# A change to a kernel

A Trainium2 kernel in raw Bass. Each change is traced through the code before it is run; then its result is given, and at the end why.

## The inputs

From the reference program:

~~~python
kernel_name = 'mk_hybrid_d1_jaxref_r8_098fc5'
~~~

The reference program's inputs, by name, type and shape:

~~~text
L0_attn_a_x: float32 [2, 1024, 128]
L0_attn_a_w_in: float32 [384, 128]
L0_attn_a_kernel_offsets: float32 [16, 16]
L0_attn_a_kernel_amplitudes: float32 [16, 16]
L0_attn_a_kernel_sharpness: float32 [16, 16]
L0_attn_b_W_in: float32 [128, 772]
L0_attn_b_conv_w: float32 [4, 512]
L0_attn_b_conv_b: float32 [512]
L0_attn_b_dt_bias: float32 [4]
L0_attn_b_A_log: float32 [4]
L0_attn_b_D: float32 [4]
L0_attn_b_norm_w: float32 [256]
L0_attn_b_W_out: float32 [256, 128]
L0_ffn_router_w: float32 [64, 128]
L0_ffn_correction_bias: float32 [64]
L0_ffn_up_w: float32 [64, 128, 64]
L0_ffn_down_w: float32 [64, 64, 128]
L0_ffn_shared_up_w: float32 [128, 256]
L0_ffn_shared_down_w: float32 [256, 128]
~~~

## The kernel

This version passes the check below. Parts that the changes do not touch are left out, as marked.

~~~python
import math
import struct
from contextlib import ExitStack
import concourse.bass as bass
from concourse import mybir
ALU = mybir.AluOpType
ACT = mybir.ActivationFunctionType
AX_X = mybir.AxisListType.X
F32 = mybir.dt.float32
BF16 = mybir.dt.bfloat16
F16 = mybir.dt.float16
F32R = mybir.dt.float32r
P = 128
D = 128
T = 2048
NT = T // P
BANK = 512
NQ = T // BANK
QT = BANK // P
LN_EPS = 1e-5
class Chain:
    def __init__(self, eng, sem, base=0):
        self.eng, self.sem, self.base, self.n = eng, sem, base, 0
# ... lines 24 to 27 left out
    def sync(self):
        self.eng.wait_ge(self.sem, self.base + self.n)
# ... lines 30 to 36 left out
    def sb(self, name, shape, dt=F32, ctx=None):
        return (ctx or self.ctx).enter_context(self.nc.sbuf_tensor(name, shape, dt))
# ... lines 39 to 50 left out
def allot_constants(m):
    m.ident = m.sb("ident", [P, P])
    m.identb = m.sb("identb", [P, P], BF16)
    m.flip_sum = m.sb("flip_sum", [P, 64], F16)
    m.pick = m.sb("pick", [P, 4, 9])
    m.upto = m.sb("upto", [P, P])
    m.after = m.sb("after", [P, P])
# ... lines 58 to 69 left out
def constants_turn(m, pool):
    nc = m.nc
    for t in (m.identb, m.flip_sum, m.pick):
# ... lines 73 to 76 left out
    pool_select(m, m.flip_sum[:], [[1, 64]], -63, ALU.not_equal, 1.0, 1).then_inc(m.turn_made, 1)
    pool.wait_ge(m.turn_made, 6)
    pool_select(m, m.flip_sum[:], [[1, 64]], -127, ALU.not_equal, 1.0, 1).then_inc(m.turn_made, 1)
# ... lines 80 to 86 left out
class LayerNorm:
    def __init__(self, m, tag, xn, xnT, bank):
        self.m, self.xn, self.xnT, self.bank = m, xn, xnT, bank
# ... lines 90 to 128 left out
    def tensor_quarter(self, pe, q):
# ... lines 130 to 132 left out
        for k in range(QT):
            last = self.m.nc.tensor.transpose(self.bank(q)[:, k * P:(k + 1) * P],
                                              self.xn[:, QT * q + k, :], self.m.ident[:])
        last.then_inc(self.turned, 1)
E_ALL = 64
# ... lines 138 to 149 left out
QH = NQ // HALVES
# ... lines 151 to 153 left out
HID_SLOTS = 4
# ... lines 155 to 164 left out
def weave(main, side):
    side = iter(side)
    due = next(side, None)
    for k, _ in enumerate(main):
        while due is not None and due <= k + 1:
            due = next(side, None)
    while due is not None:
# ... lines 172 to 196 left out
class Router:
# ... lines 198 to 201 left out
    def load(self, eng, router_w, correction_bias):
        eng.dma_start(self.rw[:], router_w).then_inc(self.rw_in, 16)
        eng.dma_start(self.cbias[:], correction_bias.rearrange("(a e) -> a e", a=1).broadcast_to([P, E_ALL])
                      ).then_inc(self.cbias_in, 16)
class FfnHead:
    def __init__(self, m, tag, b, tiles, router, xh, xl, c_rows, banks, plan, entry=None, spare=False):
# ... lines 208 to 211 left out
        self.before = None
# ... lines 213 to 220 left out
    def enter(self, eng, key):
        if key in self.entry:
            eng.wait_ge(*self.entry[key])
# ... lines 224 to 228 left out
    def tensor_program(self, pe):
        m, nc, t, at, router = self.m, self.m.nc, self.t, self.plan, self.router
        for j in range(QH):
            yield at.turn[j]
            pe.wait_ge(self.norm.norm, QT * (j + 1))
            self.enter(pe, "turn")
            for k in range(QT):
                last = nc.tensor.transpose(self.turn_bank[j][:, k * P:(k + 1) * P], t.xn[:, QT * j + k, :], m.ident[:])
            last.then_inc(self.turned, 1)
        for k in range(HT // 2):
            yield at.logits[k]
            if k == 0:
                pe.wait_ge(self.xnT_ready, QH)
                if self.before is None:
# ... lines 243 to 246 left out
            for tile in (2 * k, 2 * k + 1):
                last = nc.tensor.matmul(self.logit_bank[:, tile * E_ALL:(tile + 1) * E_ALL],
                                        t.xnT[:, tile * P:(tile + 1) * P], router.rwT[:], start=True, stop=True)
        last.then_inc(self.logits_ready, 1)
        yield at.newton + 8
        pe.wait_ge(self.rc_ready, 1)
        for k in range(QT):
            last = nc.tensor.transpose(self.c_bank[:, k * P:(k + 1) * P], t.rc[:, k, :, :].rearrange("p a e -> p (a e)"),
                                       m.ident[:])
        last.then_inc(self.rcT_done, 1)
    def scalar_program(self, a):
        nc, t, at = self.m.nc, self.t, self.plan
        yield at.var
        self.norm.scalar_root(a)
        yield at.score
# ... lines 262 to 270 left out
        yield at.root
        a.wait_ge(self.c_ready, 1)
        nc.scalar.activation(t.root, t.masked, ACT.Sqrt).then_inc(self.root_ready, 1)
    def pool_program(self, pool):
        if not self.spare:
            return
        nc, t, at = self.m.nc, self.t, self.plan
        for j in range(QH):
            yield at.turn[j]
            cols = slice(j * BANK, (j + 1) * BANK)
# ... lines 281 to 285 left out
    def vector_program(self, v):
        nc, t, at, router = self.m.nc, self.t, self.plan, self.router
        tt, ts = nc.vector.tensor_tensor, nc.vector.tensor_scalar
        yield at.var
        self.enter(v, "var")
        self.norm.vector_variance(v, 0)
        yield at.rows[0]
# ... lines 293 to 295 left out
        yield at.rows[1]
        self.norm.vector_rows(v, self.b * HT + QT, QT)
        for j in range(QH):
            cols = slice(j * BANK, (j + 1) * BANK)
            yield at.turn[j]
# ... lines 301 to 304 left out
            if not self.spare:
                yield at.turn[j] + 1
# ... lines 307 to 310 left out
        yield at.logits[0]
        if self.before is None:
# ... lines 313 to 316 left out
        place = at.route
        def more():
            nonlocal place
            place += at.every
# ... lines 321 to 323 left out
        if self.before is None:
# ... lines 325 to 386 left out
        place = at.newton
# ... lines 388 to 401 left out
        yield at.newton + 9
# ... lines 403 to 415 left out
def moe_ffn(m, tag, router_w, correction_bias, c_rows, first_done=False, out=None):
    nc = m.nc
    with ExitStack() as stage:
        m.stage = stage
        def sb(name, shape, dt=F32):
            return m.sb(f"{tag}_{name}", shape, dt, stage)
# ... lines 422 to 434 left out
        tiles = HeadTiles(sb, sb("xn", [P, HT, D])[:], sb("xnT", [D, TH])[:], [four[:, k, :, :] for k in range(4)])
# ... lines 436 to 464 left out
        def pe_units(pe):
            def up(unit):
                n, cols = unit.n, slice(unit.j * BANK, (unit.j + 1) * BANK)
# ... lines 468 to 471 left out
                for k, (w, x) in enumerate(((m.wu_h, xh[unit.b]), (m.wu_h, xl[unit.b]), (m.wu_l, xh[unit.b]))):
                    last = nc.tensor.matmul(hid[:, n % HID_SLOTS, :], w[:, unit.pp, :], x[:, cols],
                                            start=(k == 0), stop=(k == 2))
                last.then_inc(u.up_done, 1)
            def down(unit):
# ... lines 477 to 480 left out
                for k, (w, x) in enumerate(((m.wd_h, act_h), (m.wd_h, act_l), (m.wd_l, act_h))):
                    last = nc.tensor.matmul(acc[:, unit.j, :], w[:, unit.pp, :], x[:, s, :],
                                            start=(unit.pp == 0 and k == 0), stop=(unit.pp == NPAIRS - 1 and k == 2),
                                            skip_group_check=True)
                last.then_inc(u.down_done, 1)
# ... lines 486 to 493 left out
        def pe_tail(pe):
            for q in range(NQ):
                yield tail_place(q) + 4
                pe.wait_ge(u.outT_ready, q + 1)
                for k in range(QT):
                    last = nc.tensor.transpose(misc[:, q % QH, k * P:(k + 1) * P], outT[:, q % QH, k * P:(k + 1) * P],
                                               m.ident[:])
                last.then_inc(u.out_turned, 1)
# ... lines 502 to 530 left out
        def dve_units(v):
            for unit in map(Unit, range(ALL_UNITS)):
# ... lines 533 to 536 left out
                if k is None:
# ... lines 538 to 545 left out
        def dve_tail(v):
            for q in range(NQ):
# ... lines 548 to 551 left out
                if out is None:
# ... lines 553 to 555 left out
            if out is None:
                v.wait_ge(u.stats_taken, NT)
        def stage_program(head, units, tail, eng):
            def side():
                yield from head(heads[1], eng)
                yield from tail(eng)
            if heads[0]:
                run(head(heads[0], eng))
            weave(units(eng), side())
        with nc.Block() as block:
            @block.sync
            def _(sp):
# ... lines 568 to 574 left out
                if out is None:
# ... lines 576 to 591 left out
HD = D // HEADS
KERNELS = 16
BATCH = 2
L = T // BATCH
LT = L // P
G4 = 4
HEAD_GROUPS = HEADS // G4
ITERS = BATCH * HEAD_GROUPS
PIECES = 3
TERMS = ((0, 1), (0, 2), (0, 0), (1, 0), (2, 0), (1, 1))
QK_ROWS = len(TERMS) * HD
HALF = P // 2
MAX_W = 2 * L - P
COL_W = 2 * L - HALF
CHUNKS = 4
CW = COL_W // CHUNKS
STEPS = 2 * LT
ALL_STEPS = STEPS * ITERS
SLOTS = 3
OUT_COLS = G4 * (HD + 1)
# ... lines 612 to 615 left out
MAXIMA = G4 * LT // 2
# ... lines 617 to 621 left out
def step_columns(s, u):
    lh, mb = s // LT, LT - 1 - s % LT
    return lh * BANK - mb * P - u * HALF + L - HALF
class Pair:
    def __init__(self, n):
        self.n, self.phase, p = n, n // PHASE_PAIRS, n % PHASE_PAIRS
        self.it, self.lh = self.phase // 2, self.phase % 2
        self.b, self.g = self.it % BATCH, self.it // BATCH
        self.hp, self.lbq, self.mh = p // 8, p % 8 // 2, p % 2
        self.lb = self.lh * (LT // 2) + self.lbq
        self.last = p == PHASE_PAIRS - 1
def pairs_of_step(S):
    return [n for n in (AHEAD + 2 * S, AHEAD + 2 * S + 1) if n < PHASE_PAIRS * PHASES]
def phase_turned_in(S):
    return S // LT + 1 if S % LT == LT - 2 and S // LT + 1 < PHASES else None
def phase_out_in(S):
    return S // LT - 1 if S % LT == 2 and S >= LT else None
class Slots:
    def __init__(self):
# ... lines 641 to 645 left out
        for S in range(ALL_STEPS):
            pairs = pairs_of_step(S)
            if phase_out_in(S) is not None:
                self.take(("out", phase_out_in(S)), 1)
            for n in pairs[:1]:
                self.take(("pair", n), 2)
            if phase_turned_in(S) is not None:
                self.take(("maxima", phase_turned_in(S)), 1)
            for n in pairs[1:]:
# ... lines 655 to 657 left out
        self.out_bank = self.pairs_over % SLOTS
        self.others = [k for k in range(SLOTS) if k != self.out_bank]
# ... lines 660 to 663 left out
    def out(self, phase):
        at = self.start["out", phase]
        return (self.out_bank, at) if at >= self.pairs_over else (at % SLOTS, at + 1 - SLOTS)
class RowNorm:
    def __init__(self, m, tag, xn, t0, n, first=0):
        self.m, self.xn, self.tiles, self.first = m, xn, range(t0, t0 + n), first
        self.cut = slice(t0, t0 + n)
# ... lines 671 to 709 left out
def attention(m, x, w_in, offsets, amplitudes, sharpness, up_w, down_w, shared_up_w, shared_down_w,
              router_w, correction_bias, c_rows, early):
    nc = m.nc
    with ExitStack() as stage:
        before = ExitStack()
        m.stage = before
        def pre(name, shape, dt=F32):
            return m.sb(f"at_{name}", shape, dt, before)
        def sb(name, shape, dt=F32):
            return m.sb(f"at_{name}", shape, dt, stage)
        def sem(name):
            return m.sem(f"at_{name}")
        kd = nc.dram_tensor("k_parts", [HEADS, QK_ROWS, T], BF16).ap()
        qd = nc.dram_tensor("q_parts", [HEADS, QK_ROWS, T], BF16).ap()
        bias_d = nc.dram_tensor("bias_rows", [2, HEADS, 2 * L], F16).ap()
        bias_lo, bias_hi = (bias_d[k] for k in range(2))
        s1 = m.ps("at_rows", [P, SLOTS, BANK], ctx=stage)
        s2 = m.ps("at_cols", [P, 2, 2, BANK], ctx=stage)
        pv = m.ps("at_pv", [P, BANK], ctx=stage)
        xn, xnT = pre("xn", [P, NT, D]), pre("xnT", [D, T])
        wraw, wT = pre("wraw", [P, 3, D]), pre("wT", [D, 3, D])
        HG = HEADS * KERNELS // P
        off, amp, shp = pre("off", [P, HG]), pre("amp", [P, HG]), pre("shp", [P, HG])
        gau = pre("gau", [P, HG, 2 * L])
        ramp_i = gau[:, 0, :].bitcast(mybir.dt.int32)
        amp_mask, amp_of = pre("amp_mask", [P, HG, 2 * HEADS]), pre("amp_of", [P, HG, 2 * HEADS])
        b_hi, b_lo = pre("b_hi", [P, BANK], F16), pre("b_lo", [P, BANK], F16)
        parts = pre("parts", [P, BATCH, 2, PIECES, L], BF16)
        norms = [RowNorm(m, f"at{b}", xn, b * LT, LT) for b in range(BATCH)]
        before.close()
        allot_weights(m)
        m.x0 = [m.sb(f"x0_{k}", [D, TH], F32R, early) for k in ("high", "low")]
        m.stage = stage
        v_nat = sb("v_nat", [P, NT, D])
        q_st = sb("q_stack", [P, BATCH, 2, 2, BANK], BF16)
        k_st = sb("k_stack", [P, BATCH, 2, L], BF16)
        vst = sb("v_stack", [P, BATCH, LT, G4, 32])
        two_ones, warm = sb("two_ones", [32, P]), sb("warm", [P, 1])
        t_col = sb("table_cols", [P, G4, COL_W], F16)
        t_max = sb("table_max", [P, G4, MAX_W], F16)
        prob = sb("prob", [P, 2, G4, BANK])
        ramp = t_max[:].rearrange("p h n -> p (h n)")[:, 0:4 * L].bitcast(F32)
        rest, whole = prob[:, 0, :, :], prob[:, 1, :, :]
        raw = sb("raw_weights", [P, 2, 2, WCOLS])
        mx = sb("maxima", [P, MAXIMA, 2])
        mtop = sb("mtop", [P, 3, MAXIMA])
        negm = sb("negm", [P, 2, PIECES, HP_MAXIMA], BF16)
        negT = sb("negT", [PIECES * MAXIMA, P], BF16)
        oT = sb("oT", [P, BANK])
        rden = sb("rden", [P, QT, G4])
        onorm = sb("onorm", [P, QT, G4, HD])
        w_loaded, small_loaded = sem("w_loaded"), sem("small_loaded")
        x_in = [sem(f"x_in{q}") for q in range(NQ)]
        turned, xnT_ready = sem("turned"), sem("xnT_ready")
        w_turned, w_ready = sem("w_turned"), sem("w_ready")
        ramp_made, square_ready, gauss_ready = sem("ramp_made"), sem("square_ready"), sem("gauss_ready")
        mask_made, amp_ready, signs = sem("mask_made"), sem("amp_ready"), sem("signs_ready")
        bias_ready, b_hi_ready, b_lo_ready = sem("bias_ready"), sem("b_hi_ready"), sem("b_lo_ready")
        b_hi_out, b_lo_out = sem("b_hi_out"), sem("b_lo_out")
        proj_done, proj_read = sem("proj_done"), sem("proj_read")
        whole_ready, rest_ready = sem("whole_ready"), sem("rest_ready")
        high_first, high_ready = sem("high_first"), sem("high_ready")
        mid_ready, low_ready = sem("mid_ready"), sem("low_ready")
        stored = [sem("parts_out0"), sem("parts_out1")]
        v_done, v_copied = sem("v_done"), sem("v_copied")
        ones_made, ones_in = sem("ones_made"), sem("ones_in")
        vst_preset, v_ready = sem("vst_preset"), sem("v_ready")
        rest_out = sem("parts_out_rest")
        stack_in = [sem("stack_in_even"), sem("stack_in_odd")]
        max_tab_in = [sem(f"max_tab_in{hp}") for hp in range(2)]
        tab_in = [sem(f"tab_in{c}") for c in range(CHUNKS)]
        fills, slots_free = sem("slots_filled"), sem("slots_free")
        m_order, negm_ready = sem("m_order"), sem("negm_ready")
        max_in = [sem("max_in_low"), sem("max_in_high")]
        cols_ready, exp_done, pv_done = sem("cols_ready"), sem("exp_done"), sem("pv_done")
        oT_ready, o_order, x_added = sem("oT_ready"), sem("o_order"), sem("x_added")
        stats_taken = sem("stats_taken")
        raw_in = [sem("raw_in_even"), sem("raw_in_odd")]
        raw_high, raw_low = sem("raw_high"), sem("raw_low")
        slots = Slots()
        router = Router(m, sb, "at")
        tiles = HeadTiles(sb, v_nat[:, 0:HT, :], v_nat[:, HT:NT, :].rearrange("p t d -> p (t d)"),
                          [raw[:, i, j, :].rearrange("p (t e) -> p t e", e=E_ALL) for i in range(2) for j in range(2)])
        free = [s1[:, k, :] for k in slots.others]
        entry = {"var": (stats_taken, LT), "rows": (v_ready, ITERS), "turn": (slots_free, slots.pairs_over),
                 "score": (raw_low, 2 * len(WEIGHT_STEPS))}
        head = FfnHead(m, "f1", 0, tiles, router, m.x0[0][:], m.x0[1][:], c_rows, (free, free[1], free[0]),
                       AMONG_STEPS, entry, spare=True)
        KINDS = 2 * NQ
        STORES = 2 * PIECES
        FIRST_STACK = 16 * 6
        MORE_STACK = 16 * 8
        def stack_count(g):
            return FIRST_STACK + MORE_STACK * g
        def proj_bank(n):
            return s2[:, n % 4 // 2, n % 2, :]
        def v_bank(g):
            return pv[:] if g == 0 else proj_bank(g - 1)
        def part(n, piece):
            q = n // 2
            return parts[:, q // 2, n % 2, piece, q % 2 * BANK:(q % 2 + 1) * BANK]
        def takes(s, c):
            return step_columns(s, 1) < (c + 1) * CW and step_columns(s, 0) + BANK > c * CW
        chunk_ends = [max(s for s in range(STEPS) if takes(s, c)) for c in range(CHUNKS)]
        chunk_starts = [min(s for s in range(STEPS) if takes(s, c)) for c in range(CHUNKS)]
        def store_piece(eng, b, kind, piece, cut, out):
            at = [r for r, term in enumerate(TERMS) if term[1 - kind] == piece]
            step = at[1] - at[0] if len(at) > 1 else 1
            rows = (kd, qd)[kind][:, :, b * L:(b + 1) * L].rearrange("h (d r) l -> (h d) r l", d=HD)
            src = parts[cut, b, kind, piece, :].unsqueeze(1).broadcast_to([cut.stop - cut.start, len(at), L])
            eng.dma_start(rows[cut, at[0]:at[-1] + 1:step, :], src).then_inc(out, 16)
        def store_bias(eng, to, b_rows, out, c):
            eng.dma_start(to[:, c * BANK:(c + 1) * BANK], b_rows[32 * c:32 * c + HEADS, :]).then_inc(out, 16)
        def toeplitz(row, h0, nh, parts, c0, n):
            a = row[h0:h0 + nh, c0:c0 + n]
            return bass.AP(tensor=a.tensor, offset=a.offset, ap=[[1, parts], [2 * L, nh], [1, n]])
        def load_max_tables(eng, g, hp):
            for h in (2 * hp, 2 * hp + 1):
                eng.dma_start(t_max[:, h:h + 1, :],
                              toeplitz(bias_hi, G4 * g + h, 1, P, 0, MAX_W)).then_inc(max_tab_in[hp], 16)
        def load_table(eng, g, c):
            for r, row in ((0, bias_hi), (HALF, bias_lo)):
                eng.dma_start(t_col[r:r + HALF, :, c * CW:(c + 1) * CW],
                              toeplitz(row, G4 * g, G4, HALF, c * CW, CW)).then_inc(tab_in[c], 16)
        def load_q(eng, g, b, lh):
            for j in range(2):
                c0 = b * L + lh * BANK
                eng.dma_start(q_st[HALF * j:HALF * j + QK_ROWS, b, lh, :, :],
                              qd[G4 * g + j:G4 * g + G4:2, :, c0:c0 + BANK].rearrange("h r l -> r h l")
                              ).then_inc(stack_in[b], 16)
        def send_maxima(eng, phase, halves=(0, 1)):
            eng.wait_ge(slots_free, slots.end["maxima", phase])
            b, lh = phase // 2 % 2, phase % 2
            for j in halves:
                r = HALF * j + QK_ROWS
                n = PIECES * HP_MAXIMA
                eng.dma_start(q_st[r:r + PIECES, b, lh, :, :].rearrange("p h (t l) -> p (h t) l", l=P),
                              negT[j * n:(j + 1) * n, :]).then_inc(max_in[lh], 16)
        def load_k(eng, g, b, c0, n):
            for j in range(2):
                eng.dma_start(k_st[HALF * j:HALF * j + QK_ROWS, b, :, c0:c0 + n],
                              kd[G4 * g + j:G4 * g + G4:2, :, b * L + c0:b * L + c0 + n].rearrange("h r l -> r h l")
                              ).then_inc(stack_in[b], 16)
        def load_weights(eng, k):
            up, down = raw[:, k % 2, 0, :], raw[:, k % 2, 1, :]
            if k == 0:
                eng.dma_start(up[:, 0:SHARED * P], shared_up_w).then_inc(raw_in[0], 16)
                eng.dma_start(down[:, 0:SHARED * P].rearrange("p (s d) -> p s d", s=SHARED),
                              shared_down_w.rearrange("(s p) d -> p s d", p=P)).then_inc(raw_in[0], 16)
                return
            e = 2 * WPAIRS * (k - 1)
            eng.dma_start(up.rearrange("p (e i) -> p e i", i=HID),
                          up_w[e:e + 2 * WPAIRS].rearrange("e d i -> d e i")).then_inc(raw_in[k % 2], 16)
            eng.dma_start(down.rearrange("p (n d) -> p n d", d=D),
                          down_w[e:e + 2 * WPAIRS].rearrange("(n a) i d -> (a i) n d", a=2)).then_inc(raw_in[k % 2], 16)
        def weight_cut(k):
            return slice(0, SHARED) if k == 0 else slice(SHARED + WPAIRS * (k - 1), SHARED + WPAIRS * k)
        with nc.Block() as block:
            @block.sync
            def _(sp):
                rows = x.rearrange("b (q t p) d -> (b q) p t d", p=P, t=QT)
                for q in range(NQ):
                    sp.dma_start(m.x[:, QT * q:QT * (q + 1), :], rows[q]).then_inc(x_in[q], 16)
                pieces = list(enumerate((high_ready, mid_ready, low_ready)))
                sp.wait_ge(high_first, 2)
                for piece, ready in pieces:
                    sp.wait_ge(ready, 4 if piece else 2)
                    for kind in range(2):
                        store_piece(sp, 0, kind, piece, slice(0, G4 * HD), stored[0])
                    if piece == 0:
                        sp.wait_ge(b_hi_ready, 1)
                        for c in range(2, 4):
                            store_bias(sp, bias_hi, b_hi, b_hi_out, c)
                sp.wait_ge(stored[0], 16 * STORES)
                load_k(sp, 0, 0, 0, L)
                for lh in range(2):
                    load_q(sp, 0, 0, lh)
                router.load(sp, router_w, correction_bias)
                sp.wait_ge(b_lo_ready, 1)
                for c in range(4):
                    store_bias(sp, bias_lo, b_lo, b_lo_out, c)
                for piece, _ in pieces:
                    for kind in range(2):
                        store_piece(sp, 0, kind, piece, slice(G4 * HD, P), rest_out)
                sp.wait_ge(ones_made, 1)
                for j in range(2):
                    r = HALF * j + QK_ROWS
                    sp.dma_start(k_st[r:r + PIECES].rearrange("p b h l -> p (b h l)").bitcast(F32)
                                 .rearrange("p (n c) -> p n c", c=P),
                                 two_ones[0:PIECES, :].unsqueeze(1).broadcast_to([PIECES, BATCH * L // P, P])
# ... lines 900 to 902 left out
                for c in range(CHUNKS):
                    load_table(sp, 0, c)
                for piece, ready in pieces:
                    sp.wait_ge(ready, 8 if piece else 6)
                    for kind in range(2):
                        store_piece(sp, 1, kind, piece, slice(0, P), stored[1])
                send_maxima(sp, 0, (1,))
                sp.wait_ge(stored[1], 16 * STORES)
                load_k(sp, 0, 1, 0, L)
                for lh in range(2):
                    load_q(sp, 0, 1, lh)
                sp.wait_ge(rest_out, 16 * STORES)
                for S in range(ALL_STEPS):
                    it, s = S // STEPS, S % STEPS
                    b, g = it % BATCH, it // BATCH
                    more = g + 1 < HEAD_GROUPS
                    if phase_turned_in(S) is not None:
                        send_maxima(sp, phase_turned_in(S))
# ... lines 921 to 925 left out
                    if more:
                        for p in map(Pair, pairs_of_step(S)):
                            if p.b == 1 and p.lh == 1 and p.lbq == LT // 2 - 1 and p.mh == 1:
                                sp.wait_ge(slots_free, slots.end["pair", p.n])
                                load_max_tables(sp, g + 1, p.hp)
                        if b == 1 and s in chunk_ends:
                            sp.wait_ge(cols_ready, 2 * (S + 1))
                            for c in range(CHUNKS):
                                if chunk_ends[c] == s:
                                    load_table(sp, g + 1, c)
                        if s in (LT - 1, LT + 3, STEPS - 1):
                            sp.wait_ge(cols_ready, 2 * (S + 1))
# ... lines 938 to 945 left out
            def pool_program(pool):
                tt = nc.gpsimd.tensor_tensor
                nc.gpsimd.iota(ramp_i, [[1, 2 * L]], base=1 - L, channel_multiplier=0).then_inc(ramp_made, 1)
# ... lines 949 to 973 left out
                def take_v(it):
                    b, c0 = it % BATCH, it // BATCH * G4 * HD
                    nc.gpsimd.tensor_copy(
                        vst[:, b, :, :, 0:HD],
                        v_nat[:, b * LT:(b + 1) * LT, c0:c0 + G4 * HD].rearrange("p t (h d) -> p t h d", h=G4)
# ... lines 979 to 981 left out
                for it in range(BATCH):
                    take_v(it)
                constants_rest(m, pool)
                def split_weights(k):
# ... lines 986 to 991 left out
                    for a, (high, low) in enumerate(((m.wu_h, m.wu_l), (m.wd_h, m.wd_l))):
# ... lines 993 to 996 left out
                for S in range(ALL_STEPS):
                    if S % STEPS == 0 and S >= STEPS and S // STEPS + 1 < ITERS:
                        pool.wait_ge(pv_done, S)
                        take_v(S // STEPS + 1)
# ... lines 1001 to 1003 left out
            def tensor_program(pe):
                mm = nc.tensor.matmul
                pe.wait_ge(w_loaded, 16)
                pe.wait_ge(m.ident_made, 1)
                for a in range(3):
                    last = nc.tensor.transpose(pv[:, a * P:(a + 1) * P], wraw[:, a, :], m.ident[:])
                last.then_inc(w_turned, 1)
                def turn_rows(q):
                    pe.wait_ge(norms[q // 2].norm, QT * (q % 2 + 1))
                    for k in range(QT):
                        last = nc.tensor.transpose(s1[:, q % 2, k * P:(k + 1) * P], xn[:, QT * q + k, :], m.ident[:])
                    last.then_inc(turned, 1)
                def project(n):
                    pe.wait_ge(xnT_ready, n // 2 + 1)
                    mm(proj_bank(n), wT[:, (0, 2)[n % 2], :], xnT[:, n // 2 * BANK:(n // 2 + 1) * BANK],
                       start=True, stop=True).then_inc(proj_done, 1)
                turn_rows(0)
                turn_rows(1)
                pe.wait_ge(w_ready, 2)
                for n in range(KINDS // 2):
                    project(n)
                pe.wait_ge(amp_ready, 1)
                pe.wait_ge(gauss_ready, HG)
                for g in range(HG):
                    for c in range(4):
                        last = mm(s1[32 * c:32 * (c + 1), 2, :], amp_of[:, g, :], gau[:, g, c * BANK:(c + 1) * BANK],
                                  start=(g == 0), stop=(g == HG - 1))
                last.then_inc(bias_ready, 1)
                turn_rows(2)
                turn_rows(3)
                def second_batch():
                    for n in range(KINDS // 2, KINDS):
                        pe.wait_ge(proj_read, n - 3)
                        project(n)
                    yield
                    for g in range(NQ):
                        if g:
                            pe.wait_ge(high_ready, KINDS // 2 - 2 + g)
                        for k in range(QT):
                            t = g * QT + k
                            last = mm(v_bank(g)[:, k * P:(k + 1) * P], xnT[:, t * P:(t + 1) * P], wT[:, 1, :],
                                      start=True, stop=True)
                            if k % 2 == 1:
                                if k == QT - 1:
                                    last.then_inc(v_done, 1)
                                yield
                def rows_pair(n):
                    p, at = Pair(n), slots.start["pair", n]
                    if n % (2 * PHASE_PAIRS) == 0:
                        pe.wait_ge(stack_in[p.b], stack_count(p.g))
                    for j in range(2):
# ... lines 1055 to 1062 stand in the diff
                    pe.wait_ge(slots_free, at + 1 - SLOTS)
                    slot = s1[:, at % SLOTS, :].bitcast(BF16)
                    nc.tensor.transpose(slot[0:PIECES * MAXIMA, 0:P], negm[:].rearrange("p j a n -> p (j a n)"),
                                        m.identb[:]).then_inc(fills, 1)
                def turn_outputs(phase):
                    bank, freed = slots.out(phase)
                    pe.wait_ge(oT_ready, phase + 1)
                    pe.wait_ge(slots_free, freed)
                    for t in range(QT):
                        last = mm(s1[:, bank, t * OUT_COLS:(t + 1) * OUT_COLS], oT[:, t * P:(t + 1) * P],
                                  m.pick[:].rearrange("p h e -> p (h e)"), start=True, stop=True)
                    last.then_inc(fills, 1)
                def scores(S, hp):
                    it, s = S // STEPS, S % STEPS
                    b, lh, mb = it % BATCH, s // LT, LT - 1 - s % LT
                    if S > 0:
# ... lines 1079 to 1093 stand in the diff
                    if s == 0:
                        pe.wait_ge(v_ready, it + 1)
                    if s % LT == 0 and S > 0:
                        pe.wait_ge(oT_ready, S // LT)
                    for h in range(G4):
                        last = mm(pv[32 * h:32 * h + 32, :], vst[:, it % 2, LT - 1 - s % LT, h, :], prob[:, S % 2, h, :],
                                  start=(s % LT == 0), stop=(s % LT == LT - 1))
                    last.then_inc(pv_done, 1)
                pe.wait_ge(xnT_ready, NQ)
                pe.wait_ge(b_lo_ready, 1)
                more = second_batch()
                next(more)
                for n in range(AHEAD):
                    rows_pair(n)
                    if n:
                        next(more, None)
                    if n + 1 == TURN_FIRST_AFTER:
                        pe.wait_ge(m.turn_made, TURN_MADE)
                        turn_maxima(0)
                for _ in more:
                    pass
                pe.wait_ge(v_copied, NQ)
                pe.wait_ge(high_ready, KINDS - 2)
                pe.wait_ge(ones_in, 32)
                for S in range(ALL_STEPS):
                    it, s = S // STEPS, S % STEPS
                    pairs = pairs_of_step(S)
                    if phase_out_in(S) is not None:
                        turn_outputs(phase_out_in(S))
                    for n in pairs[:1]:
# ... lines 1124 to 1148 stand in the diff
                products(ALL_STEPS - 1)
                turn_outputs(PHASES - 1)
            def scalar_program(a):
                act = nc.scalar.activation
                for t, src in ((off, offsets), (shp, sharpness), (amp, amplitudes)):
                    a.dma_start(t[:], src.rearrange("(g h) k -> (h k) g", g=HG),
                                allow_slow_non_contiguous=True).then_inc(small_loaded, 16)
                a.dma_start(wraw[:], w_in.rearrange("(a e) d -> e a d", a=3)).then_inc(w_loaded, 16)
                def square(g):
                    act(gau[:, g, :], ramp[:], ACT.Square, bias=off[:, g:g + 1]).then_inc(square_ready, 1)
                def gaussian(g):
                    a.wait_ge(square_ready, g + 1)
                    act(gau[:, g, :], gau[:, g, :], ACT.Exp, scale=shp[:, g:g + 1]).then_inc(gauss_ready, 1)
                def high_part(n):
                    a.wait_ge(proj_done, n + 1)
                    nc.scalar.copy(part(n, 0), proj_bank(n)).then_inc(high_ready, 1)
                norms[0].scalar_root(a)
                a.wait_ge(signs, 3)
                square(0)
                a.wait_ge(w_turned, 1)
                nc.scalar.copy(wT[:, 0:2, :].rearrange("p a d -> p (a d)"), pv[:, 0:2 * D]).then_inc(w_ready, 1)
                nc.scalar.mul(wT[:, 2, :], pv[:, 2 * D:3 * D], 1.0 / math.sqrt(HD)).then_inc(w_ready, 1)
                square(1)
                for g in range(HG):
                    gaussian(g)
                    high_part(2 + g)
                a.wait_ge(bias_ready, 1)
                nc.scalar.copy(b_hi[:], s1[:, 2, :]).then_inc(b_hi_ready, 1)
                a.wait_ge(b_hi_ready, 1)
                for c in range(2):
                    store_bias(a, bias_hi, b_hi, b_hi_out, c)
                norms[1].scalar_root(a)
                a.wait_ge(b_hi_out, 64)
                for hp in range(2):
                    load_max_tables(a, 0, hp)
# ... lines 1184 to 1193 left out
                def take_outputs(phase):
                    a.wait_ge(pv_done, LT * (phase + 1))
                    if phase:
                        a.wait_ge(fills, slots.end["out", phase - 1])
                    nc.scalar.copy(oT[:], pv[:]).then_inc(oT_ready, 1)
                for S in range(ALL_STEPS):
                    if S % LT == 1 and S > 1:
                        take_outputs(S // LT - 1)
                    for hp in range(2):
                        a.wait_ge(cols_ready, 2 * S + hp + 1)
                        if S >= 2:
                            a.wait_ge(pv_done, S - 1)
                        act(prob[:, S % 2, 2 * hp:2 * hp + 2, :], s2[:, hp, :, :], ACT.Exp).then_inc(exp_done, 1)
                    yield
                take_outputs(PHASES - 1)
            def vector_program(v):
# ... lines 1210 to 1220 left out
                def rows_turned(q):
                    v.wait_ge(turned, q + 1)
                    nc.vector.tensor_copy(xnT[:, q * BANK:(q + 1) * BANK], s1[:, q % 2, :]).then_inc(xnT_ready, 1)
# ... lines 1224 to 1241 left out
                tt(b_lo[:], s1[:, 2, :], b_hi[:], ALU.subtract).then_inc(b_lo_ready, 1)
# ... lines 1243 to 1248 left out
                def pair_maxima(n):
                    p, at = Pair(n), slots.start["pair", n]
                    if p.b == 0 and p.lh == 0 and p.lbq == 0 and p.mh == 0:
                        v.wait_ge(max_tab_in[p.hp], 32 * (p.g + 1))
                    c = p.lb * P - p.mh * BANK + L - BANK
                    for j in range(2):
                        slot = s1[:, (at + j) % SLOTS, :]
                        v.wait_ge(fills, at + j + 1)
                        nc.vector.tensor_tensor_reduce(
                            out=slot, in0=slot, in1=t_max[:, 2 * p.hp + j, c:c + BANK][:, ::-1], scale=1.0,
                            scalar=-3.0e38, op0=ALU.add, op1=ALU.max,
                            accum_out=mx[:, j * HP_MAXIMA + p.hp * LT // 2 + p.lbq, p.mh:p.mh + 1]).then_inc(slots_free, 1)
                    if p.last:
                        negate_maxima(p.phase, slots.end["pair", n])
                def negate_maxima(phase, freed):
                    v.wait_ge(slots_free, freed)
                    def piece(k):
# ... lines 1266 to 1269 left out
                    ch.link(ts(piece(0), top(0), -1.0, None, ALU.mult))
                    ch.link(stt(out=top(1), in0=top(0), scalar=-1.0, in1=piece(0), op0=ALU.mult, op1=ALU.subtract))
                    ch.link(nc.vector.tensor_copy(piece(1), top(1)))
                    ch.link(tt(top(2), top(1), piece(1), ALU.subtract))
                    nc.vector.tensor_copy(piece(2), top(2)).then_inc(negm_ready, 1)
                def copy_maxima(phase):
                    v.wait_ge(fills, slots.end["maxima", phase])
                    if phase:
                        v.wait_ge(max_in[(phase - 1) % 2], 32 * ((phase - 1) // 2 + 1))
                    slot = s1[:, slots.start["maxima", phase] % SLOTS, :].bitcast(BF16)
                    nc.vector.tensor_copy(negT[:], slot[0:PIECES * MAXIMA, 0:P]).then_inc(slots_free, 1)
                def add_outputs(phase):
                    it, lh = phase // 2, phase % 2
                    c0, t0 = it // BATCH * G4 * HD, it % BATCH * LT + lh * QT
                    t4 = s1[:, slots.out(phase)[0], 0:QT * OUT_COLS].rearrange("p (t h e) -> p t h e", t=QT, h=G4)
                    v.wait_ge(fills, slots.end["out", phase])
# ... lines 1286 to 1289 left out
                    tt(onorm[:], t4[:, :, :, 0:HD], rden[:].unsqueeze(3).broadcast_to([P, QT, G4, HD]),
                       ALU.mult).then_inc(slots_free, 1)
                    v.wait_ge(slots_free, slots.end["out", phase])
                    rows = m.x[:, t0:t0 + QT, c0:c0 + G4 * HD]
                    tt(rows, rows, onorm[:].rearrange("p t h e -> p t (h e)"), ALU.add).then_inc(x_added, 1)
                    if it >= ITERS - BATCH:
# ... lines 1296 to 1302 left out
                for S in range(ALL_STEPS):
                    pairs = pairs_of_step(S)
                    if phase_out_in(S) is not None:
                        add_outputs(phase_out_in(S))
                    for n in pairs[:1]:
                        pair_maxima(n)
                    if phase_turned_in(S) is not None:
                        copy_maxima(phase_turned_in(S))
                    for n in pairs[1:]:
# ... lines 1312 to 1329 left out
SH = 4
# ... lines 1331 to 1338 left out
def mamba(m, W_in, conv_w, conv_b, dt_bias, A_log, Dskip, norm_w, W_out):
    nc = m.nc
    with ExitStack() as stage:
        m.stage = stage
        def sb(name, shape, dt=F32):
            return m.sb(f"ss_{name}", shape, dt, stage)
# ... lines 1345 to 1378 left out
        cols_turned, cols_ready = sem("cols_turned"), sem("cols_ready")
# ... lines 1380 to 1402 left out
        with nc.Block() as block:
# ... lines 1404 to 1417 left out
            def _(pe):
                mm = nc.tensor.matmul
# ... lines 1420 to 1426 left out
                for n in range(NU):
# ... lines 1428 to 1432 left out
                    mm(ps[:, 2 + n % 2, :], wx[:, blk, :], xnT[:, q * BANK:(q + 1) * BANK],
# ... lines 1434 to 1436 left out
                    mm(ps[:, 4 + n % 2, 0:ZD], xnT[:, n * P:(n + 1) * P], wzd[:],
                       start=True, stop=True).then_inc(zd_done, 1)
                pe.wait_ge(dec_ready, 1)
                for k, mask in enumerate((m.upto, m.after, m.ones)):
                    last = mm(ps[:, 6, k * NT * SH:(k + 1) * NT * SH], mask[:],
                              dec[:].rearrange("p t h -> p (t h)"), start=True, stop=True)
                last.then_inc(sums_done, 1)
                pe.wait_ge(expo_ready, 1)
                with pe.Fori(0, SEQ_CHUNKS) as i:
                    for b in range(SEQS):
# ... lines 1447 to 1449 left out
                        for k in range(3):
                            last = nc.tensor.transpose(ps[:, pb + 1, k * P:(k + 1) * P], xch[:, b, k, :], m.ident[:])
                        last.then_inc(tok_done, 1)
                        pe.wait_ge(H_ready, n + (b + 1))
                        mm(ps[:, pb + 2, 0:P], xch[:, b, 2, :], xch[:, b, 3, :], start=True, stop=True).then_inc(gt_done, 1)
                        pe.wait_ge(R_ready, n + (b + 1))
                        mm(ps[:, pb, :], m.after[:], R[:, b, :, :].rearrange("p h i -> p (h i)"),
                           start=True, stop=True).then_inc(seg_done, 1)
                    for b in range(SEQS):
# ... lines 1459 to 1461 left out
                        mm(ps[:, pb + 2, P:P + INNER], xch[:, b, 3, :], H[:, b, :, :].rearrange("p h c -> p (h c)"),
# ... lines 1463 to 1465 left out
                        for h in range(SH):
                            a = h // 2
                            last = mm(ps[:, pb + 3, h * P:(h + 1) * P], M[:, b, h, :],
                                      dtx[:, b, 2 * a:2 * a + 2, :].rearrange("p h c -> p (h c)"), start=True, stop=True)
                        last.then_inc(intra_done, 1)
                        pe.wait_ge(wxx_ready, n + (b + 1))
                        pe.wait_ge(btok_ready, n + (b + 1))
                        mm(ps[:, pb, 0:INNER], btok[:, b, :], wxx[:, b, :, :].rearrange("p h c -> p (h c)"),
# ... lines 1474 to 1477 left out
                for g in range(NT // 2 + 1):
                    if g < NT // 2:
                        if g >= 2:
                            pe.wait_ge(yT_ready, g - 1)
                        for j in range(2):
                            for c in range(2):
                                last = nc.tensor.transpose(ps[:, g % 2, (2 * j + c) * P:(2 * j + c + 1) * P],
                                                           yg[:, 2 * g + j, c * P:(c + 1) * P], m.ident[:])
                        last.then_inc(yT_done, 1)
                    if g >= 1:
# ... lines 1488 to 1491 left out
                        for j in range(2):
                            for c in range(2):
                                last = mm(ps[:, 2 + f % 2, j * P:(j + 1) * P], ygT[:, f % 2, j, c, :], wout[:, c, :],
                                          start=(c == 0), stop=(c == 1))
                        last.then_inc(out_done, 1)
            @block.scalar
            def _(a):
# ... lines 1499 to 1503 left out
                nc.scalar.copy(cols[:], ps[:, 7, 0:NV]).then_inc(cols_ready, 1)
                for q in range(2, NQ):
                    ln.scalar_quarter(a, q)
                a.wait_ge(cols_ready, 1)
                a.wait_ge(padded, 1)
                for n in range(NU):
                    q, blk = n // CB, n % CB
                    s, c0 = q // 2, (q % 2) * BANK
                    a.wait_ge(conv_done, n + 1)
                    act(xc[:, blk, s, c0:c0 + BANK], ps[:, 2 + n % 2, :], ACT.Identity,
                        bias=cbias[:, blk:blk + 1], scale=tap[:, CONV - 1, blk:blk + 1]).then_inc(raw_ready, 1)
                    if s:
                        a.wait_ge(conv_ready, n - 2 * CB + 1 if c0 else CB * (SEQ // BANK - 1) + blk + 1)
                    nc.scalar.copy(raw[:, blk, CONV - 1 + c0:CONV - 1 + c0 + BANK],
# ... lines 1518 to 1528 left out
                for n in range(NU):
                    q, blk = n // CB, n % CB
                    s, c0 = q // 2, (q % 2) * BANK
                    a.wait_ge(conv_ready, n + 1)
                    act(xc[:, blk, s, c0:c0 + BANK], xc[:, blk, s, c0:c0 + BANK], ACT.Silu).then_inc(silu_ready, 1)
# ... lines 1534 to 1538 left out
                def square(i, b):
                    n = SEQS * i
                    t = bass.ds(i + b * SEQ_CHUNKS, 1)
# ... lines 1542 to 1545 left out
                def body(i, first=False, final=False):
# ... lines 1547 to 1550 left out
                    for b in range(SEQS):
                        if not final:
                            a.wait_ge(inter_done, n + (b + 1))
                            nc.scalar.copy(xch[:, b, :, :], xc[:, :, b, bass.ds(P * i + P, P)]).then_inc(chunk_ready, 1)
# ... lines 1555 to 1573 left out
            def _(pool):
# ... lines 1575 to 1617 left out
                for b in range(SEQS):
                    make_R(b, slice(b * SEQ_CHUNKS, b * SEQ_CHUNKS + 1))
                def body(i, more):
                    n = SEQS * i
                    for b in range(SEQS):
                        t = bass.ds(i + b * SEQ_CHUNKS, 1)
# ... lines 1624 to 1627 left out
                        if more:
                            pool.wait_ge(seg_done, n + (b + 1))
                            make_R(b, bass.ds(i + (b * SEQ_CHUNKS + 1), 1))
                    for b in range(SEQS):
                        t = bass.ds(i + b * SEQ_CHUNKS, 1)
# ... lines 1633 to 1643 left out
            def _(v):
# ... lines 1645 to 1647 left out
                v.wait_ge(cols_ready, 1)
                for n in range(NU):
                    q, blk = n // CB, n % CB
                    s, c0 = q // 2, (q % 2) * BANK
                    v.wait_ge(raw_ready, n + 1)
                    v.wait_ge(conv_read, n + 1)
                    out = xc[:, blk, s, c0:c0 + BANK]
                    for k in range(CONV - 1):
                        ins = stt(out=out, in0=raw[:, blk, c0 + k:c0 + k + BANK], scalar=tap[:, k, blk:blk + 1],
# ... lines 1657 to 1670 left out
                with v.Fori(0, SEQ_CHUNKS) as i:
# ... lines 1672 to 1674 left out
                    for b in range(SEQS):
                        t = bass.ds(i + b * SEQ_CHUNKS, 1)
# ... lines 1677 to 1694 left out
                    for b in range(SEQS):
                        t = bass.ds(i + b * SEQ_CHUNKS, 1)
# ... lines 1697 to 1752 left out
def kernel(**inputs):
# ... lines 1754 to 1763 left out
    for i, (shape, dtype) in enumerate(_OUTS):
# ... lines 1765 to 1769 left out
~~~

## The check

Each version is built for the chip and then run in the instruction-level simulator with its race detector on. The run must end, and the outputs must be finite and agree with the reference within bounds. A version can fail by a data race, a semaphore race, a deadlock, NaN or inf, wrong values, a read of memory that it has not written, or a refusal by the build. The simulator fills memory that was never written with NaN and refuses most reads of bytes that still belong to an earlier tile.

## Change 1, to the kernel above

~~~diff
--- before.py
+++ after.py
@@ -1055,8 +1055,12 @@
                         r = slice(HALF * j, HALF * j + QK_ROWS)
                         if at + j >= SLOTS:
                             pe.wait_ge(slots_free, at + j + 1 - SLOTS)
-                        mm(s1[:, (at + j) % SLOTS, :], q_st[r, p.b, p.lh, p.hp, p.lbq * P:(p.lbq + 1) * P],
-                           k_st[r, p.b, p.hp, p.mh * BANK:(p.mh + 1) * BANK], start=True, stop=True).then_inc(fills, 1)
+                        for c in range(2):
+                            q0 = p.lbq * P + c * HALF
+                            last = mm(s1[c * HALF:(c + 1) * HALF, (at + j) % SLOTS, :],
+                                      q_st[r, p.b, p.lh, p.hp, q0:q0 + HALF],
+                                      k_st[r, p.b, p.hp, p.mh * BANK:(p.mh + 1) * BANK], start=True, stop=True)
+                        last.then_inc(fills, 1)
                 def turn_maxima(phase):
                     at = slots.start["maxima", phase]
                     pe.wait_ge(negm_ready, phase + 1)
@@ -1079,15 +1083,20 @@
                         pe.wait_ge(exp_done, 2 * (S - 1) + hp + 1)
                     for j in range(2):
                         r = slice(HALF * j, HALF * j + QK_ROWS + PIECES)
-                        mm(s2[:, hp, j, :], k_st[r, b, hp, mb * P:(mb + 1) * P],
-                           q_st[r, b, lh, hp, :], start=True, stop=False)
-                def biases(S, hp):
-                    for j in range(2):
+                        for u in range(2):
+                            k0 = mb * P + u * HALF
+                            mm(s2[u * HALF:(u + 1) * HALF, hp, j, :], k_st[r, b, hp, k0:k0 + HALF],
+                               q_st[r, b, lh, hp, :], start=True, stop=False)
+                def biases(S, hp, second):
+                    for r in range(2):
+                        j = 1 - r if second else r
+                        half = slice(HALF * r, HALF * (r + 1))
                         for u in range(2):
                             c = step_columns(S % STEPS, u)
-                            last = mm(s2[u * HALF:(u + 1) * HALF, hp, j, :], m.flip_sum[:],
-                                      t_col[:, 2 * hp + j, c:c + BANK], start=False, stop=True)
-                    last.then_inc(cols_ready, 1)
+                            last = mm(s2[u * HALF:(u + 1) * HALF, hp, j, :], m.flip_sum[half, :],
+                                      t_col[half, 2 * hp + j, c:c + BANK], start=False, stop=second)
+                    if second:
+                        last.then_inc(cols_ready, 1)
                 def products(S):
                     it, s = S // STEPS, S % STEPS
                     pe.wait_ge(exp_done, 2 * S + 2)
@@ -1124,25 +1133,19 @@
                         rows_pair(n)
                     if s % LT == 0:
                         pe.wait_ge(max_in[s // LT], 32 * (it + 1))
-                    if pairs:
+                    for hp in range(2):
+                        scores(S, hp)
+                    if phase_turned_in(S) is not None:
+                        turn_maxima(phase_turned_in(S))
+                    if it % BATCH == 0:
+                        for c in range(CHUNKS):
+                            if chunk_starts[c] == s:
+                                pe.wait_ge(tab_in[c], 32 * (it // BATCH + 1))
+                    for second in (False, True):
                         for hp in range(2):
-                            scores(S, hp)
-                        if phase_turned_in(S) is not None:
-                            turn_maxima(phase_turned_in(S))
-                        if it % BATCH == 0:
-                            for c in range(CHUNKS):
-                                if chunk_starts[c] == s:
-                                    pe.wait_ge(tab_in[c], 32 * (it // BATCH + 1))
-                        for hp in range(2):
-                            biases(S, hp)
-                        for n in pairs[1:]:
-                            rows_pair(n)
-                    else:
-                        for hp in range(2):
-                            scores(S, hp)
-                            biases(S, hp)
-                            if hp == 0 and phase_turned_in(S) is not None:
-                                turn_maxima(phase_turned_in(S))
+                            biases(S, hp, second)
+                    for n in pairs[1:]:
+                        rows_pair(n)
                     if S > 0:
                         products(S - 1)
                     yield
~~~

### Trace

1. The diff, hunk by hunk.
- `rows_pair`: one matmul into bank `s1[:, (at + j) % SLOTS, :]` becomes two, one per 64-partition half. The `fills` increment sits on the second.
- `scores`: one matmul into `s2[:, hp, j, :]` becomes two halves `u`, with `start=True, stop=False`.
- `biases`: the 128-row contraction of `m.flip_sum` with `t_col` becomes two 64-row contractions in two passes (`second`). `cols_ready` is incremented in the second pass only.
- Step loop: the `if pairs / else` split is replaced by a single order. `turn_maxima` and the `tab_in` waits now stand there for every step.

2. Sizes. `pick` is `[P, 4, 9]` and `OUT_COLS = G4 * (HD + 1)`, so the 9 is HD + 1. HD is then 8 and HEADS 16. `QK_ROWS` = 6*8 = 48, and 51 with `PIECES`. L = 1024, LT = 8, STEPS = 16, ITERS = 8, ALL_STEPS = 128. Row slices are 0:48 and 64:112 for the pairs, 0:51 and 64:115 for the scores.

3. `rows_pair`, first trip with `lbq` 0: c = 0 takes q columns 0:64 into partitions 0:64, and c = 1 takes columns 64:128 into partitions 64:128. Output row c*64 + i is query `lbq*P + c*64 + i`, the same row as in the unsplit product. With `lbq` 3 the columns are 384:448 and 448:512, inside BANK. Operand starts are 0 or 64 for rows and 0 or 64 for the output, both at legal tile positions; N is 512, one bank.

4. Does the second half's `start=True` harm the first half? The Trainium skill's PSUM page gives the cleared zero region as the bank times the quadrants written. Half 0 is quadrants 0 and 1, half 1 is quadrants 2 and 3. The regions are disjoint.

5. Does `last.then_inc(fills, 1)` cover the c = 0 matmul? The TensorE page states that matmuls start and complete in program order, and that one increment on the last tile is sound. The count remains one per j, so `v.wait_ge(fills, at + j + 1)` is unchanged. Slot reuse across row tiles, for example j = 1 of the next pair entering the slot that j = 0 filled, is held by `pe.wait_ge(slots_free, at + j + 1 - SLOTS)`, which follows the VectorE read.

6. `scores`. At s = 0, mb = 7: `k0` is 896 then 960, so the key columns are 896:960 and 960:1024, inside L. At s = 7, mb = 0: 0:64 and 64:128. At s = 15, mb is again 0 with lh = 1. Row u*64 + i is still key mb*128 + u*64 + i. The wait `exp_done, 2 * (S - 1) + hp + 1` precedes each hp's writes, so ScalarE's earlier read of these two banks has finished.

7. Could the check object to two open accumulation groups in one bank, at different partitions? Bias rows in the passing code open groups at `s1[32 * c:32 * (c + 1), 2, :]` for c = 0..3 with g = 0 and close them only at g = 1, without `skip_group_check`. That is the same pattern in separate quadrants, and the zero-region rule of step 4 makes it right.

8. `biases`, arithmetic. `flip_sum` is filled by selects at -63 and -127: ones where p + n = 63 and p + n = 127. Rows 0:64 therefore hold a 64x64 flip and rows 64:128 hold another. `load_table` writes `bias_hi` to `t_col[0:64]` and `bias_lo` to `t_col[64:128]`. The old K = 128 product is flip*hi + flip*lo, exactly the sum of the two half products. Both operands are F16 and start on the same partition, 0 or 64.

9. Does every (j, half) pair occur once? First pass: r = 0 goes to j = 0, r = 1 to j = 1. Second pass: r = 0 goes to j = 1, r = 1 to j = 0. So j = 0 receives hi then lo, and j = 1 receives lo then hi. The table index `2 * hp + j` and the bank index use the same j. All have `start=False`, after the scores set the bits. The flag `stop=second` falls on the last contribution of each half.

10. Do different row tiles meet in one PSUM bank? This is the hazard the PSUM page names: two TensorE writes from different row tiles into one bank x quadrant at the same time collide. The sixteen bias matmuls in issue order are:
- 0,1: r0 to bank (0,0); 2,3: r1 to (0,1); 4,5: r0 to (1,0); 6,7: r1 to (1,1)
- 8,9: r0 to (0,1); 10,11: r1 to (0,0); 12,13: r0 to (1,1); 14,15: r1 to (1,0)

Bank (0,1) passes from row tile 1 (2,3) to row tile 0 (8,9). Matmul 8 uses array tile (r0,u0), which matmul 4 occupies before it. Matmul 2 completes before matmul 4 by program-order completion, and matmul 8 must stream through the tile after 4. Matmul 9 stands to 5 and 3 in the same way. For bank (0,0), 10 and 11 follow 6 and 7 on row tile 1, while 0 and 1 precede those. For banks (1,1) and (1,0), 12 follows 8 and 14 follows 10, with 6 and 4 completed earlier.

The first pass also matches the scores: r = j, the row tile which wrote that bank in `scores`. So the order alternates every crossing by a full round of the four array tiles, and the overlap does not arise. A detector that ignored tile occupancy and completion order could still object; the printed lines do not show its rule for TensorE against itself.

11. `cols_ready` count: hp = 0 once, hp = 1 once per step, both in the second pass, so 2 per step. ScalarE waits for `2 * S + hp + 1`: S = 0 gives 1 then 2; S = 127 gives 255 and 256. The hp = 0 increment is on matmul 11, after 0 to 3 and 8 to 10, so every write to banks (0,*) is covered. Matmuls 12 to 15 touch banks (1,*) while ScalarE reads (0,*), which are different banks. The sync queue's `cols_ready, 2 * (S + 1)` before reloading `t_col` still means that all its readers finished.

12. Step loop with pairs: out, first pair, `max_in`, scores, maxima, `tab_in`, biases, second pair is the former order. Without pairs, the old branch finished hp = 0 before scoring hp = 1; now both scores come first. Can this deadlock? Scores hp = 1 needs only step S - 1's exponentials, whose `cols_ready` was posted in the previous step, and whose `pv_done, S - 2` demand was met by `products(S - 2)` in that step. It closes.

13. `turn_maxima` without pairs: the last is S = 118 (118 % 8 = 6, phase 15). Its `negm_ready` comes from VectorE after the last pair, whose `fills` were already issued. VectorE's order (out, first pair, maxima) matches and needs no `cols_ready` of that step. The slot order in `Slots` is also unchanged. AHEAD is in left-out lines, but the relation holds for any value at which the pairs run out.

14. `tab_in` without pairs: the former else branch lacked this wait. It applies only for it even; the threshold 32 * (it // 2 + 1) equals two loads of 16 per chunk per group. The first group's loads are issued before the step loop and the later ones after earlier steps' `cols_ready`, so the wait is satisfiable.

15. Neighbours: `products(S - 1)` writes `pv`, a separate bank, and its waits stand. The fp32 sum of hi and lo is now formed in PSUM by successive adds rather than inside the array, a rounding-sized difference.

16. Weighing. Coverage of the two table halves and semaphore counts come out equal to the old ones. The riskiest new access is matmul 8, row tile 0 entering bank (0,1) after row tile 1. It is held apart by the hp = 1 matmuls of the first pass on the same array tiles and by in-order completion. The remaining doubt is a stricter row-tile rule in the detector. The forecast is a pass.

Verdict before the run: it passes the check (chance of passing: 83 in 100).

### Result

The version failed with a data race.

~~~text
PsumBankConflict: PSUM bank conflict (core 0): PE WRITE(at_cols) and the earlier PE WRITE(at_cols) both use PSUM bank 4, partitions 0-31, and nothing orders them: the earlier instruction is PE instruction #155 and engine PE is only synchronized with PE instructions through #138. PSUM collision: two Tensor Engine matmuls from different row tiles (stationary operands at SBUF partitions 64 and 0, tiling mode 64x64) write the same PSUM bank quadrant (partitions 0-63 and 0-63) without ordering. The PE array runs different row tiles of one tiling mode concurrently; on trn2 this is NRT error 1004 (PSUM_COLLISION) at 4 or more fp32 columns per matmul and silently wrong sums at 1-2 columns.
Prior Instruction I-546 :  PE Matmult out=[dt.float32@at_cols_set+512:[[2048, 64], [1, 512]]] in=[dt.float16@at_table_cols_set+509952:[[7936, 64], [1, 512]], dt.float16@flip_sum_set+4096:[[64, 64], [1, 64]]] start_tensor_calc=False stop_tensor_calc=False tile_size=(64, 64) tile_position=(64, 0) 
Current Instruction I-552 :  PE Matmult out=[dt.float32@at_cols_set+512:[[2048, 64], [1, 512]]] in=[dt.float16@at_table_cols_set+2048:[[7936, 64], [1, 512]], dt.float16@flip_sum_set:[[64, 64], [1, 64]]] start_tensor_calc=False stop_tensor_calc=True tile_size=(64, 64) tile_position=(0, 0) 
~~~

## Trying a fix

Step 10 named this pair: matmul 2 (I-546, PE #155, row tile 64) and matmul 8 (I-552, row tile 0), both on bank (0,1), the message's bank 4. Tile occupancy orders nothing; PE is synchronized only through #138. Each second pass needs a wait on its first pass.

~~~diff
--- before.py
+++ after.py
@@ -1089,4 +1089,6 @@
                                q_st[r, b, lh, hp, :], start=True, stop=False)
                 def biases(S, hp, second):
+                    if second:
+                        pe.wait_ge(bias_ready, 2 * S + hp + 2)
                     for r in range(2):
                         j = 1 - r if second else r
@@ -1098,4 +1100,6 @@
                     if second:
                         last.then_inc(cols_ready, 1)
+                    else:
+                        last.then_inc(bias_ready, 1)
                 def products(S):
                     it, s = S // STEPS, S % STEPS
~~~

`bias_ready` stands at 1 after the bias rows and gains two counts per step, so `2 * S + hp + 2` names the first pass of that `hp`. Matmuls 3 and 7 carry the increments, and `exp_done` already orders the next step's scores. Reuse needs no new semaphore; earlier waits for 1 are likely the only others. Left-out users of the semaphore or a hidden second fault are the remaining risk. Chance of passing: 86 in 100.

The patched version passed the check.

The run confirms that the check accepts the ordering `bias_ready` supplies; it was not run on a chip. This cures the fault: each second pass waits for its own `hp`'s first pass, and matmuls 4 to 7 may still be in flight when 8 is released. It rules out overlap between the two passes of one `hp`. "Needs a wait" names one remedy, not the only kind. "Tile occupancy orders nothing" says more than the message, which finds only that nothing orders this pair. The remark on "earlier waits for 1" has one printed case, `a.wait_ge(bias_ready, 1)`; for the rest it was a guess at left-out lines.

## Why change 1 failed

The deciding rule is on the Trainium skill's PSUM page: different row tiles may not access one bank at the same time, and software must synchronize them. Before the change, `m.flip_sum[:]` contracted all 128 rows, so `biases` had no such crossing among its own writes. The page measured a collision error for overlapping row tiles. Whether this spacing overlaps on a chip is unsettled, since the TensorE page reports matmuls completing in program order.

The trace in hindsight. Step 10 went wrong. It listed the very pair and closed it with "the overlap does not arise", taking tile occupancy and in-order completion for synchronization, although the PSUM page that it cited leaves the ordering to software. It noticed that a detector ignoring occupancy "could still object", and step 16 kept that as a residual doubt while repeating that matmul 8 "is held apart".

Step 10's own table gives the same crossing on all four banks: 8, 10, 12 and 14 each enter a bank last written from the other row half. The patched version has two waits per step, before 8 and before 12; the first also covers 10 and the second 14.

Step 9's coverage and step 11's count stand: each table half is used once per head, and `cols_ready` gains 2 per step. Step 12 is one product off: `pv_done` reaches S - 2 with `products(S - 3)`, one step earlier than it says, so its finding of no deadlock still holds.

To carry over. When matmuls of one tiling mode from different row tiles write one PSUM bank and quadrant, whether or not they accumulate, check that a wait or an explicit drain orders the later write after the earlier one; spacing by issue order does not satisfy this check.
